# A change to a kernel

A Trainium2 kernel in Tile. Each change is traced through the code before it is run; then its result is given, and at the end why.

## The kernel

This version passes the check below.

~~~python
from contextlib import ExitStack
import concourse.bass as bass
import concourse.tile as tile
from concourse import mybir
from concourse.bass import ts
from concourse.masks import make_identity
from concourse._compat import with_exitstack
F32 = mybir.dt.float32
BF16 = mybir.dt.bfloat16
I32 = mybir.dt.int32
U32 = mybir.dt.uint32
AF = mybir.ActivationFunctionType
ALU = mybir.AluOpType
AX = mybir.AxisListType
PSUM = bass.MemoryType.PSUM
P = 128
L = 256
TB = 512
NSEQ = TB // L
NTT = TB // P
NGR = 2
SL = 256
BIG = 3.0e38
RSQRT = float(0x5F3759DF)
@with_exitstack
def tile_layers(
    ctx: ExitStack,
    tc: tile.TileContext,
    xT: bass.AP,
    wvT: bass.AP,
    bv: bass.AP,
    woT: bass.AP,
    bo: bass.AP,
    w_x: bass.AP,
    w_dt: bass.AP,
    b_dt: bass.AP,
    a_log: bass.AP,
    d_skip: bass.AP,
    w_so: bass.AP,
    b_so: bass.AP,
    gate_w: bass.AP,
    w1: bass.AP,
    w2: bass.AP,
    outT: bass.AP,
):
    nc = tc.nc
    NTOK = xT.shape[1]
    NE, _, FF = w1.shape
    NFC = FF // P
    R = w_dt.shape[0]
    NS = a_log.shape[1]
    GT = NTOK // NGR
    GB = GT // TB
    GN = GT // P
    NJ = (2 * GT + NE * (SL - 1)) // SL
    SC = SL // P
    W = P + 1
    NSL = NJ * SL
    const = ctx.enter_context(tc.tile_pool(name="const", bufs=1))
    res = ctx.enter_context(tc.tile_pool(name="res", bufs=2))
    wk = ctx.enter_context(tc.tile_pool(name="wk", bufs=2))
    sm = ctx.enter_context(tc.tile_pool(name="sm", bufs=2))
    fp = ctx.enter_context(tc.tile_pool(name="fp", bufs=3))
    sp = ctx.enter_context(tc.tile_pool(name="sp", bufs=2))
    ps = ctx.enter_context(tc.tile_pool(name="ps", bufs=1, space=PSUM))
    def matmul(out, lhsT, rhs, start=True, stop=True):
        nc.tensor.matmul(out=out, lhsT=lhsT, rhs=rhs, start=start, stop=stop)
    def bank(tag, name, shape=(P, TB)):
        return ps.tile(list(shape), F32, tag=tag, name=name)
    def load(name, shape, src, engine):
        t = const.tile(shape, F32, tag=name, name=name)
        engine.dma_start(out=t, in_=src)
        return t
    def load_x(b):
        t = wk.tile([P, TB], F32, tag="xT", name=f"xT_{b}", bufs=4)
        nc.sync.dma_start(out=t, in_=xT[:, ts(b, TB)])
        return t
    wv_s = load("wv_s", [P, P], wvT, nc.scalar)
    wo_s = load("wo_s", [P, P], woT, nc.scalar)
    xT_s = {b: load_x(b) for b in range(4)}
    bv_s = load("bv_s", [P, 1], bv, nc.scalar)
    bo_s = load("bo_s", [P, 1], bo, nc.scalar)
    gw_s = load("gw_s", [P, NE], gate_w, nc.scalar)
    wx_s = load("wx_s", [P, R + 2 * NS], w_x, nc.scalar)
    wdt_s = load("wdt_s", [R, P], w_dt, nc.scalar)
    bdt_s = load("bdt_s", [P, 1], b_dt, nc.scalar)
    na_s = load("na_s", [P, NS], a_log, nc.scalar)
    dsk_s = load("dsk_s", [P, 1], d_skip, nc.scalar)
    wso_s = load("wso_s", [P, P], w_so, nc.scalar)
    bso_s = load("bso_s", [P, 1], b_so, nc.scalar)
    ident = const.tile([P, P], F32, tag="ident", name="ident")
    make_identity(nc, ident)
    def filled(name, shape, value, dtype=F32):
        t = const.tile(shape, dtype, tag=name, name=name)
        nc.gpsimd.memset(t, value)
        return t
    ones_d = filled("ones_d", [P, P], 1.0 / P)
    blank = filled("blank", [P, SC, W], 0.0)
    nc.gpsimd.iota(
        blank[:, :, P : P + 1].bitcast(U32), pattern=[[0, SC], [0, 1]], base=2 * GT,
        channel_multiplier=0,
    )
    onesb = filled("onesb", [P, P], 1.0, BF16)
    before = const.tile([P, P], BF16, tag="before", name="before")
    nc.gpsimd.affine_select(
        out=before, in_=onesb, pattern=[[1, P]], compare_op=ALU.is_gt, fill=0.0, base=0,
        channel_multiplier=-1,
    )
    rank = const.tile([P, GN, NE], F32, tag="rank", name="rank")
    for e in range(NE):
        nc.gpsimd.memset(rank[:, :, e : e + 1], float(NE - e))
    tcarry = filled("tcarry", [P, NE, GN], 1.0)
    nc.gpsimd.memset(tcarry[:, :, 0:1], 0.0)
    tileno = const.tile([1, NJ, NE], F32, tag="tileno", name="tileno")
    nc.gpsimd.iota(
        tileno, pattern=[[1, NJ], [0, NE]], base=0, channel_multiplier=0,
        allow_small_or_imprecise_dtypes=True,
    )
    goal = const.tile([P, 2, GN], U32, tag="goal", name="goal")
    nc.gpsimd.iota(goal, pattern=[[1, 2], [2 * P, GN]], base=0, channel_multiplier=2)
    one_c = filled("one_c", [P, 1], 1.0)
    lneps = filled("lneps", [P, 1], 13.815510557964274)
    ones_l = filled("ones_l", [P, L], 1.0)
    decay = []
    for i in range(2):
        t = const.tile([P, 2, NSEQ, L], F32, tag=f"decay{i}", name=f"decay{i}")
        nc.gpsimd.memset(t[:, :, :, 0:1], 0.0)
        decay.append(t)
    slots = [
        [tc.dram_tile([NSL, W], F32, name=f"slots{k}_{g}") for k in range(2)] for g in range(NGR)
    ]
    ys = [tc.dram_tile([2 * GT, P], F32, name=f"ys_{g}") for g in range(NGR)]
    def clear(g, k):
        nc.sync.dma_start(
            out=slots[g][k - 1].rearrange("(j p c) w -> p j (c w)", p=P, c=SC),
            in_=blank.rearrange("p c w -> p (c w)").unsqueeze(1).to_broadcast([P, NJ, SC * W]),
        )
    clear(0, 1)
    pt = bank("t", "wvt_p")
    nc.tensor.transpose(pt[:, 0:P], wv_s, ident)
    wv_t = wk.tile([P, P], F32, tag="wtmp", name="wv_t")
    nc.vector.tensor_copy(wv_t, pt[:, 0:P])
    pw = bank("h", "watt_p")
    matmul(pw[:, 0:P], wv_t, wo_s)
    wvo = wk.tile([P, P], F32, tag="wtmp", name="wvo")
    nc.vector.tensor_copy(wvo, pw[:, 0:P])
    centre = wk.tile([P, P], F32, tag="wtmp", name="centre")
    nc.gpsimd.tensor_tensor(centre, ident, ones_d, ALU.subtract)
    pw = bank("t", "wcen_p")
    matmul(pw[:, 0:P], centre, wvo)
    iw = const.tile([P, 2, P], F32, tag="iw", name="iw")
    nc.gpsimd.tensor_copy(iw[:, 0, :], ident)
    nc.vector.tensor_copy(iw[:, 1, :], pw[:, 0:P])
    pb = bank("h", "batt_p")
    bvw = wk.tile([P, P], F32, tag="wtmp", name="bvw")
    nc.vector.tensor_copy(bvw, bv_s.to_broadcast([P, P]))
    bow = wk.tile([P, P], F32, tag="wtmp", name="bow")
    nc.vector.tensor_copy(bow, bo_s.to_broadcast([P, P]))
    matmul(pb[:, 0:P], bvw, wo_s, True, False)
    matmul(pb[:, 0:P], bow, ident, False, True)
    batt = const.tile([P, P], F32, tag="batt", name="batt")
    nc.vector.tensor_copy(batt, pb[:, 0:P])
    st = [dict() for _ in range(NGR)]
    for g in range(NGR):
        st[g]["x"] = res.tile([P, GN, P], F32, tag="x", name=f"x_{g}")
        st[g]["stats"] = res.tile([P, GN, 6], F32, tag="stats", name=f"stats_{g}")
    def rows(tag, name):
        return res.tile([P, GN, P], F32, tag=tag, name=name, bufs=3)
    def rstd_of(stats, n, name):
        def small(tag):
            return sm.tile([P, n], F32, tag=f"{tag}{n}", name=f"{tag}_{name}")
        mean, d, v = small("mean"), small("dif"), small("var")
        nc.vector.tensor_tensor(d, stats[:, :, 1], stats[:, :, 4], ALU.subtract)
        nc.vector.tensor_tensor(v, stats[:, :, 2], stats[:, :, 5], ALU.add)
        nc.vector.scalar_tensor_tensor(d, d, 0.25, d, ALU.mult, ALU.mult)
        nc.vector.tensor_scalar(v, v, 1.0 / P, 1e-5, ALU.mult, ALU.add)
        nc.vector.tensor_tensor(v, v, d, ALU.add)
        r, t = small("rstd"), small("rt")
        nc.vector.tensor_scalar(
            r.bitcast(I32), v.bitcast(I32), -0.5, RSQRT, ALU.mult, ALU.add
        )
        for _ in range(3):
            nc.vector.tensor_tensor(t, r, r, ALU.mult)
            nc.vector.scalar_tensor_tensor(t, t, -0.5, v, ALU.mult, ALU.mult)
            nc.vector.scalar_tensor_tensor(r, t, 1.5, r, ALU.add, ALU.mult)
        nc.vector.tensor_tensor(mean, stats[:, :, 1], stats[:, :, 4], ALU.add)
        nc.vector.scalar_tensor_tensor(mean, mean, -0.5, r, ALU.mult, ALU.mult)
        return r, mean
    def statistics(g, lo, n):
        for t in range(lo, lo + n):
            nc.vector.bn_stats(out=st[g]["stats"][:, t, :], in_=st[g]["x"][:, t, :])
    def normalize(out, g, lo, n, r, m):
        for t in range(n):
            nc.scalar.activation(
                out[:, t, :], st[g]["x"][:, lo + t, :], AF.Identity,
                bias=m[:, t : t + 1], scale=r[:, t : t + 1],
            )
    def transposed(x, lo, tag, name):
        pt = bank(tag, name)
        for t in range(NTT):
            nc.tensor.transpose(pt[:, ts(t, P)], x[:, lo + t, :], ident)
        return pt
    def attention(g, half):
        s = st[g]
        n = 2 * NTT
        lo = half * n
        pas = []
        for i in range(2):
            b = g * GB + 2 * half + i
            if b + 4 < NTOK // TB and b not in xT_s:
                xT_s[b] = load_x(b)
            xt = xT_s.pop(b)
            pa = bank("BC"[i], f"pa_{b}", [P, NTT, 2, P])
            for t in range(NTT):
                matmul(pa[:, t], xt[:, ts(t, P)], iw)
            pas.append(pa)
            if b + 4 < NTOK // TB:
                xT_s[b + 4] = load_x(b + 4)
        yield
        sts = sm.tile([P, n, 6], F32, tag="sts", name=f"sts_{g}_{half}")
        for t in range(n):
            nc.vector.bn_stats(out=sts[:, t, :], in_=pas[t // NTT][:, t % NTT, 0, :])
        r, _ = rstd_of(sts, n, f"a{g}_{half}")
        for t in range(n):
            nc.vector.scalar_tensor_tensor(
                s["x"][:, lo + t, :], pas[t // NTT][:, t % NTT, 1, :], r[:, t : t + 1], batt,
                ALU.mult, ALU.add,
            )
        for i in range(2):
            x = s["x"][:, lo + i * NTT : lo + (i + 1) * NTT, :]
            nc.vector.tensor_tensor(x, x, pas[i][:, :, 0, :], ALU.add)
        yield
        yield from gate(g, half, 1)
    def gate(g, half, k):
        s = st[g]
        n = 2 * NTT
        lo = half * n
        if half == 0:
            s["lg"] = res.tile([P, GN, NE], F32, tag="lg", name=f"lg{k}_{g}")
            s["xn"] = rows("u", f"xn{k}_{g}")
        statistics(g, lo, n)
        r, m = rstd_of(s["stats"][:, lo : lo + n, :], n, f"f{k}_{g}_{half}")
        for i in range(2):
            at = lo + i * NTT
            normalize(s["xn"][:, at : at + NTT, :], g, at, NTT, r[:, ts(i, NTT)], m[:, ts(i, NTT)])
            yield
            pt = transposed(s["xn"], at, "t", f"xnT{k}_{g}_{half}_{i}")
            xnT = wk.tile([P, TB], F32, tag="xnT", name=f"xnTs{k}_{g}_{half}_{i}")
            nc.scalar.copy(xnT, pt)
            yield
            lp = bank("t", f"lp{k}_{g}_{half}_{i}", [P, NTT, NE])
            for t in range(NTT):
                matmul(lp[:, t, :], xnT[:, ts(t, P)], gw_s)
            nc.vector.tensor_copy(s["lg"][:, at : at + NTT, :], lp)
            yield
    def route(g, k):
        s = st[g]
        def small(tag, width=NE, dtype=F32):
            return sm.tile([P, GN, width], dtype, tag=tag, name=f"{tag}{k}_{g}")
        def wide(t):
            return t.to_broadcast([P, GN, NE])
        lg = s["lg"]
        ohs, tops = [], []
        for i in range(2):
            top, at, oh = small(f"top{i}", 1), small(f"at{i}", 1), small(f"oh{i}")
            nc.vector.tensor_reduce(top, lg, AX.X, ALU.max)
            nc.vector.tensor_tensor(oh, lg, wide(top), ALU.is_equal)
            nc.vector.tensor_tensor(oh, oh, rank, ALU.mult)
            nc.vector.tensor_reduce(at, oh, AX.X, ALU.max)
            nc.vector.tensor_tensor(oh, rank, wide(at), ALU.is_equal)
            if i == 0:
                rest = small("rest")
                nc.vector.scalar_tensor_tensor(rest, oh, -BIG, lg, ALU.mult, ALU.add)
                lg = rest
            ohs.append(oh)
            tops.append(top)
        both = small("both", dtype=BF16)
        nc.vector.tensor_tensor(both, ohs[0], ohs[1], ALU.add)
        pc = bank("s", f"pc{k}_{g}", [P, 2, GN, NE])
        matmul(pc[:, 0], before, both)
        matmul(pc[:, 1], onesb, both)
        yield
        p1, p2 = small("p1", 1), small("p2", 1)
        nc.vector.tensor_tensor(p2, tops[1], tops[0], ALU.subtract)
        nc.scalar.activation(p2, p2, AF.Exp)
        def by_expert(tag, width=GN, dtype=F32):
            return sm.tile([P, NE, width], dtype, tag=tag, name=f"{tag}{k}_{g}")
        tot, cum = by_expert("tot"), by_expert("cum")
        nc.vector.tensor_copy(tot, pc[:, 1].rearrange("p t e -> p e t"))
        nc.vector.tensor_tensor_scan(
            cum.rearrange("p e t -> p (e t)"), tcarry.rearrange("p e t -> p (e t)"),
            tot.rearrange("p e t -> p (e t)"), 0.0, ALU.mult, ALU.add,
        )
        ni = by_expert("ni", 1, I32)
        nc.vector.tensor_scalar(ni, cum[:, :, GN - 1 : GN], float(SL - 1), None, ALU.add)
        nc.vector.tensor_scalar(ni, ni, 8, None, ALU.arith_shift_right)
        nt, ends = by_expert("nt", 1), by_expert("ends", 1)
        nc.vector.tensor_copy(nt, ni)
        nc.vector.tensor_tensor_scan(
            ends.rearrange("p e o -> p (e o)"), ones_l[:, :NE],
            nt.rearrange("p e o -> p (e o)"), 0.0, ALU.mult, ALU.add,
        )
        starts = by_expert("starts", 1)
        nc.vector.tensor_tensor(starts, ends, nt, ALU.subtract)
        nc.vector.tensor_tensor(cum, cum, tot, ALU.subtract)
        off = by_expert("off")
        nc.vector.scalar_tensor_tensor(
            off, starts.to_broadcast([P, NE, GN]), float(SL), cum, ALU.mult, ALU.add
        )
        slot = small("slot")
        nc.vector.tensor_tensor(slot, pc[:, 0], off.rearrange("p e t -> p t e"), ALU.add)
        s["idx"] = []
        for i in range(2):
            m, f, u = small("m"), small("sf", 1), small(f"idx{i}", 1, U32)
            nc.vector.tensor_tensor(m, ohs[i], slot, ALU.mult)
            nc.vector.tensor_reduce(f, m, AX.X, ALU.add)
            nc.vector.tensor_copy(u, f)
            s["idx"].append(u)
        nc.vector.tensor_scalar(p1, p2, 1.0, None, ALU.add)
        nc.vector.reciprocal(p1, p1)
        nc.vector.tensor_tensor(p2, p2, p1, ALU.mult)
        s["p"] = (p1, p2)
        yield
        over = sm.tile([1, NJ, NE], F32, tag="over", name=f"over{k}_{g}")
        ej = sm.tile([1, NJ], F32, tag="ej", name=f"ej{k}_{g}")
        s["eji"] = sm.tile([1, NJ], I32, tag="eji", name=f"eji{k}_{g}")
        def tile_experts():
            nc.vector.tensor_tensor(
                over, ends[0:1].rearrange("p e o -> p o e").to_broadcast([1, NJ, NE]), tileno,
                ALU.is_le,
            )
            nc.vector.tensor_reduce(ej, over, AX.X, ALU.add)
            nc.vector.tensor_scalar(s["eji"], ej, float(NE - 1), None, ALU.min)
        key = f"in{k}_{g}"
        for b in range(GB):
            lo = b * NTT
            for i in range(2):
                r = wk.tile([P, NTT, W], F32, tag="row", name=f"row{k}_{g}_{b}_{i}", bufs=4)
                nc.vector.tensor_tensor(
                    r[:, :, 0:P], s["xn"][:, lo : lo + NTT, :],
                    s["p"][i][:, lo : lo + NTT, :].to_broadcast([P, NTT, P]), ALU.mult,
                )
                nc.vector.tensor_copy(
                    r[:, :, P : P + 1].bitcast(U32), goal[:, i, lo : lo + NTT].unsqueeze(2)
                )
                for t in range(NTT):
                    inst = nc.gpsimd.indirect_dma_start(
                        out=slots[g][k - 1],
                        out_offset=bass.IndirectOffsetOnAxis(ap=s["idx"][i][:, lo + t, :], axis=0),
                        in_=r[:, t, :],
                        in_offset=None,
                    )
                    tc.declare_no_dep(inst.ins, group=key, reason="a slot has one token")
                    tc.add_to_no_dep_group(key, inst.ins)
                    if t % 2:
                        yield
            if b == 0:
                tile_experts()
    def experts(g, k, alone):
        s = st[g]
        xin = slots[g][k - 1].rearrange("(j p c) w -> j p c w", p=P, c=SC)
        key = f"out{k}_{g}"
        live = {}
        def fetch(j):
            n = f"{k}_{g}_{j}"
            e = nc.sync.value_load(s["eji"][0:1, j : j + 1], min_val=0, max_val=NE - 1)
            w1t = fp.tile([P, FF], F32, tag="w1t", name=f"w1t{n}")
            nc.sync.dma_start(out=w1t, in_=w1[bass.ds(e, 1)].rearrange("o d f -> d (o f)"))
            w2t = fp.tile([P, NFC, P], F32, tag="w2t", name=f"w2t{n}")
            nc.sync.dma_start(
                out=w2t, in_=w2[bass.ds(e, 1)].rearrange("o (c p) d -> p (o c) d", p=P)
            )
            xs = fp.tile([P, SC, W], F32, tag="xs", name=f"xs{n}", bufs=5)
            nc.sync.dma_start(out=xs, in_=xin[j])
            live[j] = dict(w1=w1t, w2=w2t, xs=xs)
        def enter(j):
            v, n = live[j], f"{k}_{g}_{j}"
            pt = bank("t", f"xsT{n}", [P, SL])
            for c in range(SC):
                nc.tensor.transpose(pt[:, ts(c, P)], v["xs"][:, c, 0:P], ident)
            v["xsT"] = fp.tile([P, SL], F32, tag="xsT", name=f"xsTs{n}", bufs=2)
            if alone:
                nc.vector.tensor_copy(v["xsT"], pt)
            else:
                nc.scalar.copy(v["xsT"], pt)
        def up(j, half):
            v, n = live[j], f"{k}_{g}_{j}"
            if half == 0:
                v["h"] = fp.tile([P, NFC, SL], F32, tag="h", name=f"h{n}", bufs=2)
            if not alone:
                ph = bank("h", f"ph{n}_{half}", [P, 2, SL])
            elif half == 0:
                v["ph"] = bank("BC"[j % 2], f"ph{n}", [P, NFC, SL])
                ph = v["ph"][:, 0:2]
            else:
                ph = v["ph"][:, 2:4]
            for i in range(2):
                matmul(ph[:, i], v["w1"][:, ts(2 * half + i, P)], v["xsT"])
            h = v["h"][:, 2 * half : 2 * half + 2]
            if alone and half:
                nc.vector.tensor_scalar(h, ph, 0.0, None, ALU.max)
            else:
                nc.scalar.activation(h, ph, AF.Relu)
        def down(j, half):
            v, n = live[j], f"{k}_{g}_{j}"
            if half == 0:
                v["py"] = bank("y", f"py{n}", [P, SL])
            for c in (2 * half, 2 * half + 1):
                matmul(v["py"], v["w2"][:, c, :], v["h"][:, c], c == 0, c == NFC - 1)
            if half:
                v["yT"] = fp.tile([P, SL], F32, tag="yT", name=f"yT{n}", bufs=2)
                nc.scalar.copy(v["yT"], v["py"])
        def leave(j):
            v, n = live.pop(j), f"{k}_{g}_{j}"
            pt = bank("t" if not alone else "h", f"yr{n}", [P, SC, P])
            for c in range(SC):
                nc.tensor.transpose(pt[:, c], v["yT"][:, ts(c, P)], ident)
            yr = fp.tile([P, SC, P], F32, tag="yr", name=f"yrs{n}")
            if alone:
                nc.vector.tensor_copy(yr, pt)
            else:
                nc.scalar.copy(yr, pt)
            for c in range(SC):
                inst = nc.gpsimd.indirect_dma_start(
                    out=ys[g],
                    out_offset=bass.IndirectOffsetOnAxis(
                        ap=v["xs"][:, c, P : P + 1].bitcast(U32), axis=0
                    ),
                    in_=yr[:, c, :],
                    in_offset=None,
                    bounds_check=2 * GT - 1,
                    oob_is_err=False,
                )
                tc.declare_no_dep(inst.ins, group=key, reason="a row has one slot")
                tc.add_to_no_dep_group(key, inst.ins)
        fetch(0)
        fetch(1)
        enter(0)
        up(0, 0)
        yield
        up(0, 1)
        yield
        for j in range(NJ):
            if j + 2 < NJ:
                fetch(j + 2)
            if j + 1 < NJ:
                enter(j + 1)
            yield
            if j >= 1:
                leave(j - 1)
            yield
            if j + 1 < NJ:
                up(j + 1, 0)
            yield
            down(j, 0)
            yield
            if j + 1 < NJ:
                up(j + 1, 1)
            yield
            down(j, 1)
            yield
        leave(NJ - 1)
        yield
    def collect(g, k, b):
        y = wk.tile([P, NTT, 2, P], F32, tag="yy", name=f"yy{k}_{g}_{b}")
        nc.sync.dma_start(
            out=y.rearrange("p t i d -> p t (i d)"),
            in_=ys[g].rearrange("(t p i) d -> p t (i d)", p=P, i=2)[
                :, b * NTT : (b + 1) * NTT
            ],
        )
        x = st[g]["x"][:, b * NTT : (b + 1) * NTT, :]
        nc.vector.tensor_tensor(x, x, y[:, :, 0, :], ALU.add)
        nc.vector.tensor_tensor(x, x, y[:, :, 1, :], ALU.add)
    sel = const.tile([96, 2 * NS, P], BF16, tag="sel", name="sel")
    def mixer_weights():
        for q in range(3):
            nc.gpsimd.tensor_copy(
                sel[32 * q : 32 * q + 32],
                ident[:32, :32].unsqueeze(2).to_broadcast([32, 2 * NS, P]),
            )
        nc.scalar.activation(na_s, na_s, AF.Exp)
        nc.vector.tensor_scalar(ha_s, na_s, -0.5, None, ALU.mult)
        nc.vector.tensor_scalar(na_s, na_s, -1.0, None, ALU.mult)
        pt = bank("t", "wxr_p")
        nc.tensor.transpose(pt[0:R, 0:P], wx_s[:, 0:R], ident)
        wxr = wk.tile([R, P], F32, tag="wtmp", name="wxr")
        nc.vector.tensor_copy(wxr, pt[0:R, 0:P])
        pw = bank("t", "wd_p")
        matmul(pw[:, 0:P], wxr, wdt_s)
        nc.vector.tensor_copy(wd_s, pw[:, 0:P])
        nc.vector.tensor_scalar(wsd_s, wso_s, dsk_s, None, ALU.mult)
        nc.vector.tensor_scalar(wso_s, wso_s, 0.5, None, ALU.mult)
    ha_s = const.tile([P, NS], F32, tag="ha_s", name="ha_s")
    wd_s = const.tile([P, P], F32, tag="wd_s", name="wd_s")
    wsd_s = const.tile([P, P], F32, tag="wsd_s", name="wsd_s")
    def before_ssm(g):
        s = st[g]
        for b in range(GB):
            collect(g, 1, b)
            statistics(g, b * NTT, NTT)
            yield
        r, m = rstd_of(s["stats"], GN, f"s_{g}")
        u_all = rows("u", f"u_{g}")
        s["u"] = u_all.rearrange("p (b t) d -> p b (t d)", b=GB)
        s["delta"] = sp.tile([P, GB, TB], F32, tag="delta", name=f"delta_{g}")
        s["pieces"] = []
        yield
        for b2 in range(GB // 2):
            z = sp.tile([P, 2, TB], F32, tag="z", name=f"z_{g}_{b2}", bufs=1)
            lt = sp.tile([P, 2, TB], F32, tag="lt", name=f"lt_{g}_{b2}", bufs=1)
            for i in range(2):
                b = 2 * b2 + i
                lo = b * NTT
                xn = wk.tile([P, NTT, P], F32, tag="xnT", name=f"xns_{g}_{b}")
                normalize(xn, g, lo, NTT, r[:, lo : lo + NTT], m[:, lo : lo + NTT])
                yield
                pt = transposed(xn, 0, "t", f"uT_{g}_{b}")
                u = s["u"][:, b, :]
                nc.scalar.copy(u, pt)
                yield
                dp = bank("t", f"dp_{g}_{b}")
                matmul(dp, wd_s, u)
                nc.scalar.activation(s["delta"][:, b, :], dp, AF.Relu, bias=bdt_s)
                nc.scalar.activation(z[:, i, :], dp, AF.Abs, bias=bdt_s)
                yield
                bc = bank("t", f"bcr_{g}_{b}", [2 * NS, TB])
                matmul(bc, wx_s[:, R : R + 2 * NS], u)
                pcs = sp.tile([96, TB], BF16, tag="pieces", name=f"pieces_{g}_{b}", bufs=GB + 2)
                r1 = sp.tile([2 * NS, TB], F32, tag="r1", name=f"r1_{g}_{b}", bufs=1)
                p2 = sp.tile([2 * NS, TB], BF16, tag="p2", name=f"p2_{g}_{b}", bufs=1)
                nc.scalar.copy(pcs[0:32], bc)
                nc.vector.tensor_tensor(r1, bc, pcs[0:32], ALU.subtract)
                nc.scalar.copy(p2, r1)
                nc.vector.tensor_tensor(pcs[64:96], r1, p2, ALU.subtract)
                nc.scalar.copy(pcs[32:64], p2)
                s["pieces"].append(pcs)
                yield
            nc.scalar.activation(z, z, AF.Exp, scale=-1.0)
            nc.scalar.activation(lt, z, AF.Ln, bias=one_c)
            d = s["delta"][:, 2 * b2 : 2 * b2 + 2, :]
            nc.gpsimd.tensor_tensor(d, d, lt, ALU.add)
            nc.vector.tensor_scalar(lt, z, 1.0, -1.0, ALU.add, ALU.add)
            nc.gpsimd.tensor_tensor(z, z, lt, ALU.subtract)
            nc.gpsimd.tensor_tensor(d, d, z, ALU.add)
            yield
    def ssm(g):
        s = st[g]
        pairs = [(b, n) for b in range(GB) for n in range(0, NS, 2)]
        blocks, live = {}, {}
        def begin(b):
            delta, u = s["delta"][:, b, :], s["u"][:, b, :]
            later = sp.tile([P, NSEQ, L + 1], F32, tag="later", name=f"later_{g}_{b}")
            nc.gpsimd.memset(later[:, :, L : L + 1], 0.0)
            for q in range(NSEQ):
                nc.vector.tensor_tensor_scan(
                    later[:, q, 0:L][:, ::-1], ones_l, delta[:, ts(q, L)][:, ::-1], 0.0,
                    ALU.mult, ALU.add,
                )
            du = sp.tile([P, TB], F32, tag="du", name=f"du_{g}_{b}")
            nc.gpsimd.tensor_tensor(du, delta, u, ALU.mult)
            blocks[b] = dict(later=later, du=du, delta=delta.rearrange("p (s l) -> p s l", l=L))
        def curves(i):
            b, n = pairs[i]
            v = blocks[b]
            a = decay[i % 2]
            th = sp.tile([P, 2, TB], F32, tag="th", name=f"th_{g}_{b}_{n}", bufs=3)
            for k in range(2):
                nc.scalar.activation(
                    a[:, k, :, 1:L], v["delta"][:, :, 1:L], AF.Exp, scale=na_s[:, n + k : n + k + 1]
                )
                nc.scalar.activation(
                    th[:, k, :].rearrange("p (s l) -> p s l", l=L), v["later"][:, :, 1 : L + 1],
                    AF.Tanh, bias=lneps, scale=ha_s[:, n + k : n + k + 1],
                )
            live[i] = dict(a=a, th=th)
        def spread(i, tag, off):
            b, n = pairs[i]
            p = bank(tag, f"{tag}_{g}_{b}_{n}", [P, 2, TB])
            for k in range(2):
                matmul(p[:, k, :], sel[:, off + n + k, :], s["pieces"][b])
            live[i][tag] = p
        def weigh(i):
            b, n = pairs[i]
            v = live[i]
            v["w"] = sp.tile([P, 2, TB], F32, tag="w", name=f"w_{g}_{b}_{n}")
            du = blocks[b]["du"].unsqueeze(1).to_broadcast([P, 2, TB])
            nc.vector.tensor_tensor(v["w"], du, v["B"], ALU.mult)
        def scan(i):
            v = live[i]
            w = v["w"].rearrange("p k t -> p (k t)")
            nc.vector.tensor_tensor_scan(
                w, v["a"].rearrange("p k s l -> p (k s l)"), w, 0.0, ALU.mult, ALU.add
            )
        def read(i):
            v = live[i]
            nc.vector.scalar_tensor_tensor(v["th"], v["th"], 1.0, v["C"], ALU.add, ALU.mult)
            nc.gpsimd.tensor_tensor(v["th"], v["th"], v["w"], ALU.mult)
        def add(i):
            b, n = pairs[i]
            v = live.pop(i)
            if n == 0:
                blocks[b]["so"] = bank("s", f"so_{g}_{b}")
                matmul(blocks[b]["so"], wsd_s, s["u"][:, b, :], True, False)
            for k in range(2):
                matmul(blocks[b]["so"], wso_s, v["th"][:, k, :], False, n + k == NS - 1)
        def end(b):
            so = blocks.pop(b)["so"]
            sos = sp.tile([P, NTT, P], F32, tag="sos", name=f"sos_{g}_{b}")
            nc.scalar.activation(
                sos.rearrange("p t d -> p (t d)"), so, AF.Identity, bias=bso_s
            )
            yield
            pt = transposed(sos, 0, "t", f"soT_{g}_{b}")
            x = s["x"][:, b * NTT : b * NTT + NTT, :]
            nc.vector.tensor_tensor(x, x, pt.rearrange("p (t d) -> p t d", d=P), ALU.add)
            yield
            if b % 2:
                yield from gate(g, b // 2, 2)
        tails = []
        N = len(pairs)
        begin(0)
        curves(0)
        spread(0, "B", 0)
        spread(0, "C", NS)
        weigh(0)
        for i in range(N):
            b, n = pairs[i]
            if n == NS - 4 and b + 1 < GB:
                begin(b + 1)
            if i + 1 < N:
                curves(i + 1)
                spread(i + 1, "B", 0)
            yield
            scan(i)
            if tails:
                next(tails[0], None)
            if i >= 1:
                add(i - 1)
                if pairs[i - 1][1] == NS - 2:
                    tails = [end(pairs[i - 1][0])]
            yield
            read(i)
            if i + 1 < N:
                spread(i + 1, "C", NS)
            yield
            if i + 1 < N:
                weigh(i + 1)
            if tails:
                next(tails[0], None)
            yield
        for t in tails:
            yield from t
        add(N - 1)
        yield from end(GB - 1)
    def finish(g):
        for b in range(GB):
            collect(g, 2, b)
            pt = transposed(st[g]["x"], b * NTT, "th"[b % 2], f"oT_{g}_{b}")
            o = wk.tile([P, TB], F32, tag="xnT", name=f"oTs_{g}_{b}")
            nc.scalar.copy(o, pt)
            nc.sync.dma_start(out=outT[:, ts(g * GB + b, TB)], in_=o)
            yield
    def together(main, side=None, rate=1.0):
        due = 0.0
        for _ in main:
            due += rate
            while side is not None and due >= 1.0:
                next(side, None)
                due -= 1.0
    def chain(*gens):
        for gen in gens:
            yield from gen
    def do(f, *a):
        f(*a)
        yield
    E = mybir.EngineType
    with tc.manual_schedule(engines={E.PE, E.DVE, E.Activation, E.SP}):
        together(chain(attention(0, 0), attention(0, 1)))
        together(route(0, 1), chain(do(clear, 1, 1), attention(1, 0), attention(1, 1)), 1.0)
        together(
            experts(0, 1, True),
            chain(route(1, 1), do(mixer_weights), do(clear, 0, 2), do(clear, 1, 2)), 0.5,
        )
        e1 = experts(1, 1, False)
        together(before_ssm(0), e1, 1.0)
        together(ssm(0), e1, 1.0)
        together(e1)
        together(before_ssm(1), route(0, 2), 1.0)
        e2 = experts(0, 2, False)
        together(ssm(1), e2, 1.1)
        together(e2)
        together(route(1, 2), finish(0), 0.3)
        together(experts(1, 2, True))
        together(finish(1))
def kernel(**inputs):
    import numpy as np
    import concourse.bacc as bacc
    from concourse.bass_utils import run_bass_kernel_spmd
    a = {k.removeprefix("L0_"): np.asarray(v) for k, v in inputs.items()}
    x = a["attn_a_x"]
    b, l, d = x.shape
    heads = 16
    wv = a["attn_a_w_in"].reshape(heads, 3, d // heads, d)[:, 2].reshape(d, d)
    bv = a["attn_a_b_in"].reshape(heads, 3, d // heads)[:, 2].reshape(d, 1)
    laid = {
        "xT": x.reshape(b * l, d).T,
        "wvT": wv.T,
        "bv": bv,
        "woT": a["attn_a_w_out"].T,
        "bo": a["attn_a_b_out"].reshape(d, 1),
        "w_x": a["attn_b_W_x"],
        "w_dt": a["attn_b_W_dt"],
        "b_dt": a["attn_b_b_dt"].reshape(d, 1),
        "a_log": a["attn_b_A_log"],
        "d_skip": a["attn_b_D"].reshape(d, 1),
        "w_so": a["attn_b_W_out"],
        "b_so": a["attn_b_b_out"].reshape(d, 1),
        "gate_w": a["ffn_gate_w"],
        "w1": a["ffn_w1"],
        "w2": a["ffn_w2"],
    }
    nc = bacc.Bacc("TRN2", target_bir_lowering=False, num_devices=1)
    arrays, args = {}, []
    for name, v in laid.items():
        v = np.ascontiguousarray(v)
        arrays[f"in_{name}"] = v
        args.append(
            nc.dram_tensor(f"in_{name}", v.shape, mybir.dt.from_np(v.dtype), kind="ExternalInput").ap()
        )
    args.append(nc.dram_tensor("out_T", (d, b * l), F32, kind="ExternalOutput").ap())
    with tile.TileContext(nc) as tc:
        tile_layers(tc, *args)
    r = run_bass_kernel_spmd(nc, [arrays], core_ids=[0])
    return np.ascontiguousarray(r.results[0]["out_T"].T).reshape(b, l, d)
~~~

## The check

Each version is built for the chip and then run in the instruction-level simulator with its race detector on. The run must end, and the outputs must be finite and agree with the reference within bounds. A version can fail by a data race, a semaphore race, a deadlock, NaN or inf, wrong values, a read of memory that it has not written, or a refusal by the build. The simulator fills memory that was never written with NaN and refuses most reads of bytes that still belong to an earlier tile. Tile gives a tile its slot at its first write; tiles of one tag take their slots in the order in which the code first writes them, while other ready work may be reordered; a deadlock over slots is found when the kernel is built.

## Change 1, to the kernel above

~~~diff
--- before.py
+++ after.py
@@ -676,20 +676,22 @@
         yield
     E = mybir.EngineType
     with tc.manual_schedule(engines={E.PE, E.DVE, E.Activation, E.SP}):
-        together(chain(attention(0, 0), attention(0, 1)))
-        together(route(0, 1), chain(do(clear, 1, 1), attention(1, 0), attention(1, 1)), 1.0)
+        first = attention(0, 0)
+        next(first)
+        next(first)
+        together(chain(first, do(clear, 1, 1)), attention(0, 1), 1.0)
+        together(route(0, 1), chain(attention(1, 0), attention(1, 1)), 0.7)
         together(
             experts(0, 1, True),
             chain(route(1, 1), do(mixer_weights), do(clear, 0, 2), do(clear, 1, 2)), 0.5,
         )
-        e1 = experts(1, 1, False)
-        together(before_ssm(0), e1, 1.0)
-        together(ssm(0), e1, 1.0)
-        together(e1)
-        together(before_ssm(1), route(0, 2), 1.0)
-        e2 = experts(0, 2, False)
-        together(ssm(1), e2, 1.1)
-        together(e2)
+        side = chain(experts(1, 1, False), before_ssm(1))
+        together(before_ssm(0), side, 1.2)
+        together(ssm(0), side, 1.3)
+        together(side)
+        side = chain(route(0, 2), experts(0, 2, False))
+        together(ssm(1), side, 1.4)
+        together(side)
         together(route(1, 2), finish(0), 0.3)
         together(experts(1, 2, True))
         together(finish(1))
~~~

### Trace

1. The diff has one hunk, the issue order inside `tc.manual_schedule`.
- `attention(0, 0)` is advanced two steps by hand. Its remainder plus `clear(1, 1)` then drives `attention(0, 1)` at rate 1.0. This touches PSUM tags "B", "C", "t", `st[0]["lg"]`, `st[0]["xn"]` and `slots[1][0]`.
- `route(0, 1)` drives `attention(1, 0)`, `attention(1, 1)` at rate 0.7 instead of 1.0, without the `clear` step.
- `before_ssm(1)` joins the side chain after `experts(1, 1)`, at rates 1.2 and 1.3, then is drained. Tags "u", "delta", "pieces", "z", "lt".
- `route(0, 2)` joins the side chain before `experts(0, 2)`, under `ssm(1)`, at rate 1.4. PSUM tag "s".

2. Sizes. The input shapes are not printed, so GB is derived from the code. `attention` has two halves with `n = 2 * NTT = 8` token tiles each. `before_ssm` calls `rstd_of(s["stats"], GN, ...)` over all GN tiles, so GN = 16, GB = 4, GT = 2048. `sel` takes `ident[:32, :32]` broadcast to `2 * NS` and `bc` has `2 * NS` rows copied to `pcs[0:32]`, so NS = 16. NE is not printed: NJ = (4096 + 255·NE) // 256, which is 19 for NE = 4 and 23 for NE = 8.

3. Steps per generator. `attention` has 2 yields plus 6 in `gate`, so 8. `route` has 2 + GB·2·2 = 18 yields; the last yield is at t = 3 of the last scatter, and nothing follows it for b = 3. `experts` has 2 + 6·NJ + 1. `before_ssm` has 4 + 1 + 2·(2·4 + 1) = 23. `together` drains `main` only; `side` advances `rate` per main yield.

4. First call: is `attention(0, 1)` finished? After two `next(first)`, `first` has 6 yields left, and `do(clear, 1, 1)` adds 1, so main has 7. The side receives 7 of its 8 steps. The side steps in order:
- 1: `pa` matmuls.
- 2: `x` rows 8..15.
- 3: `statistics` and `normalize` for i = 0.
- 4: transpose and copy for i = 0.
- 5: `lp` and the copy into `lg[:, 8:12]`.
- 6: `normalize` for i = 1, writing `xn[:, 12:16]`.
- 7: `transposed` and `nc.scalar.copy(xnT, pt)` for i = 1.

Step 8 would be the `lp` matmuls and `nc.vector.tensor_copy(s["lg"][:, at : at + NTT, :], lp)` with at = 12. The generator is passed inline, has no name, and is never advanced again.

5. Recount of `first`. `next` 1 stops at the yield after the `pa` loop. `next` 2 stops at the yield after the `x` adds. The remaining code is `gate(0, 0, 1)`, with 2 × 3 = 6 yields. The `for _ in main` loop body runs 7 times, `due` reaches 1.0 each time, and there are 7 side steps. The count stands, and `lg1_0[:, 12:16, :]` is never written.

6. Ordering within that call. Main's first step creates `s["lg"]` and `s["xn"]` before side step 3 uses them. The side's B and C allocations come after `first`'s step 2 has issued all reads of `pas`, so the slots release.
Tag "t" has one slot. Main's transposed step includes its copy, and the `lp` step includes its copy. Each "t" tile is written and read within one step, so no cycle forms. `xnT` has two slots: main i = 0 is written at main step 2 and read at step 3; side i = 0 at side step 4 and read at side step 5; main i = 1 at main step 5 and read at step 6; side i = 1 at side step 7, with no reader. These fit within the two slots.

7. The first reader of `lg`. The next call starts `route(0, 1)`, whose first vector line is `nc.vector.tensor_reduce(top, lg, AX.X, ALU.max)` over the whole [P, 16, NE] tile. Rows 12..15 of `lg1_0` have no writer. It is the first tile of tag "lg", in a pool with `bufs=2`.
Two cases exist. If its bytes were never touched, the simulator holds NaN there. If they belonged to an earlier tile, the read is refused. `res` tags take their own slots and this is the first tile of the tag, so NaN fill is the likelier case.

8. Following the NaN. `top` is NaN on rows 12..15, or whatever max makes of NaN; the Trainium skill does not say. `is_equal` of NaN with anything gives 0, so `oh` = 0, `oh * rank` = 0 and `at` = 0. `is_equal(rank, 0)` is 0 because rank runs NE..1. Both one-hots are zero, `both` stays finite, and `idx` = 0 for those tokens. `p2 = tops[1] - tops[0]` carries NaN into `Exp`, `p1` and `p2`. The rows `xn * p` are then NaN and are scattered to slot 0 of `slots[0][0]`, with many writers declared independent by `declare_no_dep`. Also, `ys[0]` rows for tokens 1536..2047 are almost all never written, and `collect(0, 1, 3)` reads them. The earliest event is still the read of unwritten `lg` bytes.

9. Second call: is group 1's attention finished? Main has 18 yields at rate 0.7, which gives 12.6, so 12 side steps out of 16. `attention(1, 0)` takes 8. `attention(1, 1)` gets 4, ending after the i = 0 transpose. This chain is also inline and is dropped. So `lg1_1[:, 8:16]` and `xn1_1[:, 12:16]` are never written, yet `route(1, 1)` reads both whole. The old count was 18 steps for 1 + 16, which was complete. This is a second fault of the same kind, met later.

10. Third call is unchanged. `clear(1, 1)` now issues earlier, still before `route(1, 1)` scatters into `slots[1][0]`.

11. Can the later hunks make the build deadlock first?
- Tag "s" has one slot. `route(0, 2)` now runs under `ssm(1)`. After main yield 1, side step 1 writes `pc`. After yield 2, `due` = 0.4 + 1.4 = 1.8, and side step 2 reads `pc` fully. `so` for b = 0 is first written in `add(0)` at i = 1, later than that, so there is no overlap.
- Tag "u" has three slots. The order is xn1_0, xn1_1, u_0, then xn2_0 (`gate` at `end(1)` of `ssm(0)`) and u_1. `ssm(0)` has about 128 + 8 yields. The side gets 27 steps under `before_ssm(0)`, and `experts(1, 1)` needs 141 for NE = 8, so `before_ssm(1)` starts near main yield 88, in block 2. By then xn1_0 and xn1_1 are released, and u_0, xn2_0 and u_1 make three.
- "pieces" has 6 slots. Group 0 blocks 0 and 1 are released by then, with 2 and 3 live. Group 1's four tiles bring the total to 6, which fits for NE = 8. For a smaller NE it starts earlier and could block, and NE is not printed.
- "delta" has two slots for two groups.

No certain cycle is found.

12. Weighing. The missing last step of `attention(0, 1)` is certain on every schedule. It leaves `lg[:, 12:16]` unwritten, and the first instruction of `route(0, 1)` reads it. The truncated `attention(1, 1)` follows. A slot deadlock is possible but not shown. The fault may be reported as NaN rather than as an unwritten read, since `top` and `p2` turn NaN at once. The first event is a read of a partly unwritten tile, so the forecast is a failure by an unwritten read, with NaN as the close alternative.

Verdict before the run: it reads memory that it has not written, or goes out of bounds (chance of passing: 2 in 100).

### Result

The version read memory that it had not written, or went out of bounds.

~~~text
RuntimeError: Attempt to read data for sbuf tensor lg1_0_246 (id: 59) accessed memory that's partially uninitialized
~~~

## Trying a fix

Step 4 found this fault: `lg1_0` in the message is group 0's `lg`, whose rows 12..15 miss `attention(0, 1)`'s eighth step. Step 9 gives the same slip for `attention(1, 1)`. Both side generators need a name and a drain before their readers; the rates can stay.

~~~diff
--- before.py
+++ after.py
@@ -680,6 +680,10 @@
         next(first)
         next(first)
-        together(chain(first, do(clear, 1, 1)), attention(0, 1), 1.0)
-        together(route(0, 1), chain(attention(1, 0), attention(1, 1)), 0.7)
+        side = attention(0, 1)
+        together(chain(first, do(clear, 1, 1)), side, 1.0)
+        together(side)
+        side = chain(attention(1, 0), attention(1, 1))
+        together(route(0, 1), side, 0.7)
+        together(side)
         together(
             experts(0, 1, True),
~~~

The drains issue the eighth step of `attention(0, 1)` and the last four of the 16 steps for group 1, so both `lg` tiles and both `xn` tiles are whole before routing. The failing version was built, so its later order had no slot deadlock, and the added steps write and read each "t" bank in one step. What remains is a fault in the interleaved `before_ssm(1)` or `route(0, 2)` that the early stop hid; the tag counts make that unlikely. Chance of passing: 88 in 100.

The patched version passed the check.

The run confirms that the patched version passes, though it was not run on a chip. The patch cures the fault and keeps the change's pairings and rates, but four steps of `attention(1, 1)` no longer overlap `route(0, 1)`. That second drain was not tested alone. "need a name and a drain" is too strong: an inline side at rate 1.2 would get 8 of 8 steps. `together(route(1, 2), finish(0), 0.3)` still rests on such a count.

## Why change 1 failed

The rule comes from the code: `together` drains only `main`, and `side` gets `rate` steps per main yield and no more. The original kernel ran `attention(0, 1)` as `main`, and gave group 1's chain 18 steps for its 17, so every write was issued before its reader.

A chip would be harmed too: 512 tokens of group 0 and 1024 of group 1 would be routed on logits that no instruction computed.

The trace in hindsight. Step 4 decided it, and step 5 confirmed it. The counts in steps 3 and 9 hold. Step 7 is false in setting NaN fill against a refused read: the simulator refused the read of the partly unwritten tile. The values that step 8 follows were therefore not reached, and step 12's doubt about a NaN report is settled. Step 2 inferred GN = 16 and NS = 16 without printed shapes, and step 11 took NE = 8 as a case. Its deadlock doubt is settled: the failing version was built, and the patched version keeps those later calls and passed.

To carry over. When a change alters the rate, the pairing or the number of steps of interleaved generators under a driver that drains only `main`, count main yields times rate against the side's steps. Check that each side has issued its last write before the first reader of that write.
